# A change to a kernel

A Trainium2 kernel in Tile for eight cores. Each change is traced through the code before it is run; then its result is given, and at the end why.

## The inputs

From the reference program:

~~~python
kernel_name = 'mk_decoder_preln_d1_seqx_r4_d85932'
~~~

The reference program's inputs, by name, type and shape, before any split over the cores:

~~~text
x: bfloat16 [4, 512, 256]
ctx_1024: bfloat16 [4, 64, 256]
L0_attn_query_proj: bfloat16 [16, 16, 256]
L0_attn_key_proj: bfloat16 [16, 16, 256]
L0_attn_value_proj: bfloat16 [16, 64, 256]
L0_attn_output_proj: bfloat16 [256, 16, 64]
L0_xattn_fm_w: bfloat16 [16, 16]
L0_xattn_fm_b: bfloat16 [16]
L0_xattn_fc_w: bfloat16 [256, 512]
L0_xattn_fc_b: bfloat16 [256]
L0_ffn_W_r: bfloat16 [256, 256]
L0_ffn_W_k: bfloat16 [256, 256]
L0_ffn_W_v: bfloat16 [256, 256]
L0_ffn_mu_r: bfloat16 [256]
L0_ffn_mu_k: bfloat16 [256]
~~~

## The kernel

This version passes the check below.

~~~python
import ml_dtypes
import numpy as np
import concourse.bass as bass
from concourse import mybir
from concourse.libnrt import (
    PhysicalAddress,
    get_dma_mask_from_physical,
    logical_to_physical_core_id,
)
F = mybir.ActivationFunctionType
A = mybir.AluOpType
X = mybir.AxisListType.X
BF = mybir.dt.bfloat16
F32 = mybir.dt.float32
HF = mybir.dt.float16
POOL = mybir.EngineType.Pool
B_WO, B_FC, B_WV, B_RK, NB = 0, 8, 12, 14, 22
def input_shard_spec():
    ab = ("core_a", "core_b")
    every = ("core_a", "core_b", "hbm")
    return {
        "x": (ab, None, None),
        "ctx_1024": (ab, None, None),
        "L0_attn_query_proj": (None, "hbm", None),
        "L0_attn_key_proj": ("hbm", None, None),
        "L0_attn_value_proj": ("hbm", None, None),
        "L0_attn_output_proj": (every, None, None),
        "L0_xattn_fc_w": (every, None),
        "L0_ffn_W_r": (every, None),
        "L0_ffn_W_k": (every, None),
        "L0_ffn_W_v": (every, None),
    }
def _peer(arm, rank):
    lg = arm.logical - arm.logical % 8 + rank
    phys = logical_to_physical_core_id(lg % 128, arm.node_id_4, trn_type="TRN2")
    return PhysicalAddress.from_phys(phys), get_dma_mask_from_physical(arm.pa.phys, phys)
def _consts():
    c = np.zeros((128, 128 + 128 + 2 + 8), np.float32)
    i = np.arange(128)
    c[i, i] = 1.0
    c[:, 128:256] = i[:, None] // 16 == i[None, :] // 16
    par = (i // 16) % 2
    c[:, 256] = par == 0
    c[:, 257] = par == 1
    c[:, 258:266] = (i[:, None] // 16 == np.arange(8)[None, :]) / 16.0
    sel = np.zeros((16, 1024), np.float32)
    for h in range(16):
        sel[h, 64 * h : 64 * h + 64] = -1.0
    return c.astype(ml_dtypes.bfloat16), sel.astype(ml_dtypes.bfloat16), np.eye(128, dtype=np.float16)
def kernel(tc, ins, outs):
    nc = tc.nc
    out = outs[0]
    cst_np, sel_np, idh_np = _consts()
    cst_d = nc.inline_tensor(cst_np, name="cst_tab")
    sel_d = nc.inline_tensor(sel_np, name="sel_tab")
    idh_d = nc.inline_tensor(idh_np, name="idh_tab")
    ALL = [list(range(8))]
    with (
        tc.sbuf_pool(name="w", bufs=1) as wp,
        tc.sbuf_pool(name="wk", bufs=2) as kp,
        tc.psum_pool(name="px", bufs=1) as px,
        tc.manual_schedule(),
    ):
        def T(shape, dt, name):
            return wp.tile(shape, dt, name=name)
        xn = T([128, 4, 256], BF, "xn")
        cst = T([128, 266], BF, "cst")
        idh_t = T([128, 128], HF, "idh")
        sel = T([16, 1024], BF, "sel")
        wqk = T([128, 2, 256], BF, "wqk")
        wv = T([128, 4, 256], BF, "wv")
        wn = T([32, NB * 128], HF, "wn")
        wrk = T([32, 2, 256], HF, "wrk")
        mub = T([32, 2, 256], HF, "mub")
        fmw = T([16, 16], BF, "fmw")
        fmb_c = T([16, 1], BF, "fmb_c")
        fmb_r = T([1, 16], BF, "fmb_r")
        fcb = T([1, 256], BF, "fcb")
        ctx2 = T([128, 256], BF, "ctx2")
        xw = T([128, 2, 256], BF, "xw")
        g = T([128, 8, 2, 256], BF, "g")
        win = [T([128, 2, 256], HF, f"win{i}") for i in range(4)]
        all_w = T([128, 8, NB * 32], HF, "all_w")
        mine = T([128, NB * 32], HF, "mine")
        hrecv = T([128, 2], HF, "hrecv")
        hsend = T([128, 2], HF, "hsend")
        eps = T([128, 1], F32, "eps")
        ones = T([1, 128], BF, "ones")
        dum = T([128, 1], F32, "dum")
        zer = T([128, 512], BF, "zer")
        xr = ins["x"][0].rearrange("(t p) d -> p t d", p=128)
        nc.sync.dma_start(out=xn[:, 0:2, :], in_=xr[:, 0:2, :])
        nc.scalar.dma_start(out=xn[:, 2:4, :], in_=xr[:, 2:4, :])
        nc.sync.dma_start(out=wqk[:, 0, :], in_=ins["L0_attn_query_proj"].rearrange("k h d -> h k d"))
        nc.scalar.dma_start(out=wqk[:, 1, :], in_=ins["L0_attn_key_proj"].rearrange("h k d -> (h k) d"))
        nc.sync.dma_start(out=cst[:], in_=cst_d[:, :])
        nc.sync.dma_start(
            out=wv[:],
            in_=ins["L0_attn_value_proj"].rearrange("h v d -> (h v) d").rearrange("(t p) d -> p t d", p=128),
        )
        nc.sync.dma_start(out=idh_t[:], in_=idh_d[:, :])
        nc.gpsimd.dma_start(out=wn[:, 0:1024], in_=ins["L0_attn_output_proj"].rearrange("d h v -> d (h v)"))
        nc.gpsimd.dma_start(out=wn[:, 1024:1536], in_=ins["L0_xattn_fc_w"][:, :])
        nc.gpsimd.dma_start(out=wrk[:, 0, :], in_=ins["L0_ffn_W_r"][:, :])
        nc.gpsimd.dma_start(out=wrk[:, 1, :], in_=ins["L0_ffn_W_k"][:, :])
        nc.gpsimd.dma_start(
            out=mub[:, 0, :], in_=ins["L0_ffn_mu_r"].rearrange("(o p) -> o p", o=1).broadcast_to([32, 256])
        )
        nc.gpsimd.dma_start(
            out=mub[:, 1, :], in_=ins["L0_ffn_mu_k"].rearrange("(o p) -> o p", o=1).broadcast_to([32, 256])
        )
        nc.gpsimd.dma_start(out=wn[:, 1536:1792], in_=ins["L0_ffn_W_v"][:, :])
        nc.sync.dma_start(out=ctx2[0:64, :], in_=ins["ctx_1024"][0])
        nc.sync.dma_start(out=ctx2[64:128, :], in_=ins["ctx_1024"][0])
        nc.sync.dma_start(out=fmw[:], in_=ins["L0_xattn_fm_w"][:, :])
        nc.sync.dma_start(out=fmb_c[:], in_=ins["L0_xattn_fm_b"].rearrange("(p o) -> p o", o=1))
        nc.sync.dma_start(out=fmb_r[:], in_=ins["L0_xattn_fm_b"].rearrange("(o p) -> o p", o=1))
        nc.sync.dma_start(out=fcb[:], in_=ins["L0_xattn_fc_b"].rearrange("(o p) -> o p", o=1))
        nc.sync.dma_start(out=sel[:], in_=sel_d[:, :])
        pid = nc.sync.partition_id()
        half = pid & 1
        nc.sync.dma_start(out=xw[:], in_=ins["x"][0, bass.ds(half * 256, 256), :].rearrange("(t p) d -> p t d", p=128))
        ident = cst[:, 0:128]
        idh = idh_t[:]
        bmask = cst[:, 128:256]
        mk8 = cst[:, 258:266]
        nc.vector.memset(zer[:].bitcast(F32), 0.0)
        nc.vector.memset(eps[:], 1e-5)
        nc.scalar.activation(dum[:], eps[:], F.Abs_reciprocal_sqrt)
        nc.vector.memset(hrecv[:], 0.0)
        nc.vector.memset(ones[:], 1.0)
        nc.vector.memset(g[:].bitcast(F32), 0.0)
        VB = T([128, 8, 2, 33], BF, "VB")
        cc_cm = tc.collective(
            replica_groups=ALL,
            shared_outs=[g[:], hrecv[:], all_w[:]] + [w_[:] for w_ in win],
            sems=8,
        )
        cc = cc_cm.__enter__()
        ps_cm = tc.psum_pool(name="ps", bufs=1)
        pp = ps_cm.__enter__()
        def S(shape=(128, 2, 512), dt=F32, name="s"):
            return pp.tile(list(shape), dt, name=name, tag="s", bufs=3)
        def O(shape=(128, 512), dt=F32, name="o"):
            return pp.tile(list(shape), dt, name=name, tag="o", bufs=1)
        def PX(shape=(128, 512), dt=F32, name="o"):
            return px.tile(list(shape), dt, name=name, tag="x", bufs=1)
        wt = O(name="wt")
        for _ in range(9):
            nc.tensor.matmul(wt[:], zer[:, 0:128], zer[:])
        mv = T([128, 4, 2], F32, "mv")
        rs = T([128, 4], F32, "rs")
        xh = T([128, 4, 256], HF, "xh")
        bn = T([128, 4, 6], F32, "bn")
        wqkT = T([128, 2, 2, 128], HF, "wqkT")
        wvT = T([128, 2, 512], HF, "wvT")
        xT = T([128, 2, 512], HF, "xT")
        tpw = S((128, 2, 2, 128), BF, "tpw")
        for i in range(2):
            for b in range(2):
                nc.tensor.transpose(tpw[:, i, b, :], wqk[:, i, 128 * b : 128 * b + 128], ident)
        for t in range(4):
            nc.vector.bn_stats(bn[:, t, :], xn[:, t, :])
            nc.vector.bn_aggr(mv[:, t, :], bn[:, t, :])
            nc.scalar.activation(rs[:, t : t + 1], mv[:, t, 1:2], F.Abs_reciprocal_sqrt, bias=eps[:])
            if t == 1:
                nc.scalar.copy(wqkT[:], tpw[:])
        tpv = S((128, 2, 512), BF, "tpv")
        for b in range(2):
            for r in range(4):
                nc.tensor.transpose(tpv[:, b, 128 * r : 128 * r + 128], wv[:, r, 128 * b : 128 * b + 128], ident)
        tpx = S((128, 2, 512), HF, "tpx")
        for t in range(4):
            nc.vector.tensor_scalar(
                xh[:, t, :], xn[:, t, :], mv[:, t, 0:1], rs[:, t : t + 1], op0=A.subtract, op1=A.mult
            )
            for b in range(2):
                nc.tensor.transpose(tpx[:, b, 128 * t : 128 * t + 128], xh[:, t, 128 * b : 128 * b + 128], idh)
        nc.scalar.copy(wvT[:], tpv[:])
        nc.vector.tensor_copy(xT[:, 0, :], tpx[:, 0, :])
        nc.scalar.copy(xT[:, 1, :], tpx[:, 1, :])
        mpar = T([128, 2], F32, "mpar")
        nc.vector.tensor_copy(mpar[:], cst[:, 256:258])
        qT = T([128, 512], HF, "qT")
        kM = [T([128, 512], HF, f"kM{i}") for i in range(2)]
        qk = S(name="qk")
        for i in range(2):
            for b in range(2):
                nc.tensor.matmul(qk[:, i, :], wqkT[:, i, b, :], xT[:, b, :], start=b == 0, stop=b == 1)
        nc.scalar.mul(qT[:], qk[:, 0, :], 0.25)
        for c in range(2):
            sl = slice(256 * c, 256 * c + 256)
            nc.vector.tensor_scalar(kM[0][:, sl], qk[:, 1, sl], mpar[:, 0:1], None, op0=A.mult)
        nc.scalar.activation(kM[1][:], qk[:, 1, :], F.Copy, scale=mpar[:, 1:2])
        vN = T([128, 4, 8, 64], HF, "vN")
        def emit_v(t):
            vv = (O if t % 2 == 0 else PX)(name="vv")
            for b in range(2):
                nc.tensor.matmul(
                    vv[:], xT[:, b, 128 * t : 128 * t + 128], wvT[:, b, :], start=b == 0, stop=b == 1
                )
            dst = vN[:, t].rearrange("p h v -> p (h v)")
            if t < 2:
                nc.scalar.copy(dst, vv[:])
            else:
                nc.vector.tensor_copy(dst, vv[:])
        def wsl(blk):
            return all_w[:, :, 32 * blk : 32 * blk + 32]
        WK = T([128, 2, 2, 256], HF, "WK")
        def emit_w_fold():
            wab = wn[:, B_RK * 128 :].rearrange("p (a i c) -> p a i c", a=2, i=2)
            nc.gpsimd.tensor_tensor(wab[:, 0], wrk[:], mub[:], op=A.mult)
            nc.gpsimd.tensor_tensor(wab[:, 1], wrk[:], wab[:, 0], op=A.subtract)
        def emit_w_pack():
            tw = O((128, NB, 32), HF, "tw")
            for j in range(NB):
                nc.tensor.transpose(tw[:, j, :], wn[:, 128 * j : 128 * j + 128], idh[0:32, 0:32])
            nc.scalar.copy(mine[:], tw[:].rearrange("p a b -> p (a b)"))
            cc.remote_dma_broadcast_einops(all_w[:], mine[:], remote_sem=cc.sems[7], repeat="R p f -> S p R f")
        def emit_w_land():
            cc.wait_inc(cc.sems[7], 16, acquire=[all_w[:]])
            for ab in range(2):
                for c in range(2):
                    nc.gpsimd.tensor_copy(
                        WK[:, ab, c, :].rearrange("p (r j) -> p r j", r=8), wsl(B_RK + 4 * ab + 2 + c)
                    )
        BdT = T([128, 128], HF, "BdT")
        bcol = T([128, 2], F32, "bcol")
        KB = T([128, 2, 2, 8, 64], BF, "KB")
        ctxT = T([128, 2, 128], HF, "ctxT")
        KT = T([128, 2, 2, 64], BF, "KT")
        R16 = T([16, 8, 16], BF, "R16")
        FM = T([16, 8, 16], BF, "FM")
        br = T([1, 16, 16], BF, "br")
        def emit_ctx0():
            nc.gpsimd.memset(VB[:], 0.0)
            nc.gpsimd.memset(VB[0:64, :, 0, 32:33], 1.0)
            nc.gpsimd.memset(VB[64:128, :, 1, 32:33], 1.0)
            nc.gpsimd.tensor_copy(R16[:], ident[0:16, 0:16].unsqueeze(1).broadcast_to([16, 8, 16]))
            nc.gpsimd.tensor_copy(FM[:], fmw[:].unsqueeze(1).broadcast_to([16, 8, 16]))
            nc.gpsimd.tensor_copy(br[:], fmb_r[:].unsqueeze(1).broadcast_to([1, 16, 16]))
        def emit_ctx1():
            pc = PX((128, 256), F32, "pc")
            r16 = R16[:].rearrange("p a b -> p (a b)")
            nc.tensor.matmul(pc[:, 0:128], FM[:].rearrange("p a b -> p (a b)"), r16)
            nc.tensor.matmul(pc[:, 128:129], r16, fmb_c[:])
            nc.vector.tensor_tensor(BdT[:], pc[:, 0:128], bmask, op=A.mult)
            nc.vector.tensor_copy(bcol[:, 0:1], pc[:, 128:129])
            nc.vector.tensor_scalar(bcol[:, 1:2], pc[:, 128:129], -1.0, None, op0=A.mult)
            tw = O((128, 2, 128), BF, "tw")
            for b in range(2):
                nc.tensor.transpose(tw[:, b, :], ctx2[:, 128 * b : 128 * b + 128], ident)
            nc.vector.tensor_copy(ctxT[:], tw[:])
        def emit_ctx2():
            zc = PX((128, 512), F32, "zc")
            for b in range(2):
                nc.tensor.matmul(zc[:, 256 + 64 * b : 320 + 64 * b], BdT[:], ctxT[:, b, 0:64])
            for b in range(2):
                zb = zc[:, 128 * b : 128 * b + 128]
                nc.tensor.matmul(zb, ones[:], br[:].rearrange("p a b -> p (a b)")[:, 0:128], start=True, stop=False)
                nc.tensor.matmul(zb, ctxT[:, b, :], BdT[:], start=False, stop=True)
            zk = zc[:, 256:384].rearrange("p (b k) -> p b k", b=2)
            nc.scalar.activation(KT[:, 0], zk, F.Exp, bias=bcol[:, 0:1])
            nc.scalar.activation(KT[:, 1], zk, F.Exp, bias=bcol[:, 1:2], scale=-1.0)
            zv = zc[:, 0:256].rearrange("p (i h e) -> p i h e", i=8, h=2)
            for h in range(2):
                rows = slice(64 * h, 64 * h + 64)
                nc.scalar.activation(VB[rows, :, h, 0:16], zv[rows, :, h, :], F.Exp)
                nc.scalar.activation(VB[rows, :, h, 16:32], zv[rows, :, h, :], F.Exp, scale=-1.0)
        def emit_kb(s):
            for b in range(2):
                nc.gpsimd.tensor_tensor(
                    KB[:, s, b],
                    KT[:, s, b, :].unsqueeze(1).broadcast_to([128, 8, 64]),
                    mk8.unsqueeze(2).broadcast_to([128, 8, 64]),
                    op=A.mult,
                )
        sums = T([128, 8, 4], F32, "sums")
        rec = T([128, 8, 4], F32, "rec")
        nmx = T([128, 8, 4], F32, "nmx")
        vs = T([128, 8, 4, 64], HF, "vs")
        E = [kp.tile([128, 4, 512], HF, name=f"E{i}", tag=f"E{i}", bufs=1) for i in range(3)]
        sc = {}
        def emit_S(gi):
            h, m2 = gi // 2, gi % 2
            rows = slice(32 * (h // 2), 32 * (h // 2) + 32)
            sc[gi] = S(name="sc")
            for j in range(2):
                m = 2 * m2 + j
                nc.tensor.matmul(sc[gi][:, j, :], kM[h % 2][rows, 128 * m : 128 * m + 128], qT[rows, :])
        def emit_max(gi):
            h, m2 = gi // 2, gi % 2
            nc.vector.tensor_reduce(nmx[:, h, 2 * m2 : 2 * m2 + 2], sc[gi][:], op=A.max, axis=X, negate=True)
        def emit_exp(gi):
            h, m2 = gi // 2, gi % 2
            for j in range(2):
                m = 2 * m2 + j
                nc.scalar.activation(
                    E[h % 3][:, m, :], sc[gi][:, j, :], F.Exp, bias=nmx[:, h, m : m + 1],
                    accum_out=sums[:, h, m : m + 1],
                )
        def emit_vs(h, eng, ms=slice(0, 4)):
            n = ms.stop - ms.start
            nc.vector.reciprocal(rec[:, h, ms], sums[:, h, ms])
            eng.tensor_tensor(
                vs[:, h, ms], vN[:, ms, h, :], rec[:, h, ms].unsqueeze(2).broadcast_to([128, n, 64]), op=A.mult
            )
        po = [None]
        def emit_AV(h, ms=(0, 1, 2, 3)):
            hi = h % 2
            if hi == 0 and ms[0] == 0:
                po[0] = O(name="po")
            for m in ms:
                nc.tensor.matmul(
                    po[0][64 * hi : 64 * hi + 64, :], vs[:, h, m, :], E[h % 3][:, m, :], start=m == 0, stop=m == 3
                )
        def emit_send(i):
            oT = kp.tile([128, 512], HF, name="oT")
            if i < 3:
                nc.vector.tensor_copy(oT[:], po[0][:])
            else:
                nc.vector.tensor_copy(oT[:, 0:256], po[0][:, 0:256])
                nc.scalar.copy(oT[:, 256:512], po[0][:, 256:512])
            for arm in tc.SwitchCoreId([POOL]):
                me = arm.logical % 8
                q = me % 2
                pa, mask = _peer(arm, me ^ 1)
                assert mask == 0xFFFF
                cc.remote_dma_fused(
                    [
                        bass.RemoteDMATransfer(
                            dma_engine_mask=mk,
                            src=oT[:, 256 * hf : 256 * hf + 256],
                            dst=bass.Dst(win[i][:, q, :], rid=to.rid, pnc=to.pnc, write_sem=cc.sems[i].sem),
                        )
                        for mk, hf, to in ((0x00FF, 1 - q, pa), (0xFF00, q, arm.pa))
                    ]
                )
        def emit_recv(i):
            cc.wait_inc(cc.sems[i], 16, acquire=[win[i][:]])
        emit_w_fold()
        emit_ctx0()
        emit_S(0)
        emit_S(1)
        emit_max(0)
        emit_v(0)
        emit_v(1)
        emit_exp(0)
        emit_max(1)
        emit_S(2)
        emit_exp(1)
        emit_max(2)
        emit_v(2)
        emit_v(3)
        emit_w_pack()
        for gi in range(2, 16):
            h = gi // 2
            if gi + 1 < 16:
                emit_S(gi + 1)
            if gi == 15:
                emit_vs(7, nc.vector, slice(0, 2))
            if gi % 2 == 0:
                emit_vs(h - 1, nc.gpsimd if h != 7 else nc.vector)
            emit_exp(gi)
            if gi + 1 < 16:
                emit_max(gi + 1)
            if gi % 2 == 0:
                emit_AV(h - 1)
                if h % 2 == 0:
                    emit_send(h // 2 - 1)
            if gi == 15:
                emit_AV(7, (0, 1))
            if gi == 4:
                emit_ctx1()
            elif gi == 6:
                emit_w_land()
                emit_ctx2()
                emit_kb(0)
            elif gi == 8:
                emit_kb(1)
            if gi == 10:
                emit_recv(0)
            elif gi == 14:
                emit_recv(1)
        emit_vs(7, nc.vector, slice(2, 4))
        nc.scalar.activation(dum[:], sums[:, 7, 3:4], F.Abs_reciprocal_sqrt)
        emit_AV(7, (2, 3))
        emit_send(3)
        emit_recv(2)
        emit_recv(3)
        x1 = px.tile([128, 2, 256], F32, name="x1", tag="x", bufs=1)
        for t in range(2):
            nc.tensor.matmul(x1[:, t, :], ident, xw[:, t, :], start=t == 0, stop=False, skip_group_check=True)
        for i in range(4):
            for t in (1, 0):
                for q in range(2):
                    nc.tensor.matmul(
                        x1[:, t, :].rearrange("p (r j) -> p r j", r=8),
                        win[i][:, q, 128 * t : 128 * t + 128], wsl(B_WO + 4 * q + i),
                        start=False, stop=(i == 3 and q == 1), skip_group_check=True,
                    )
        ps_cm.__exit__(None, None, None)
        pq_cm = tc.psum_pool(name="pq", bufs=1)
        pq = pq_cm.__enter__()
        def S2(shape, dt, name):
            return pq.tile(list(shape), dt, name=name, tag="s2", bufs=2)
        def O2(shape, dt, name):
            return pq.tile(list(shape), dt, name=name, tag="o2", bufs=3)
        TT = (1, 0)
        def layernorm(dst):
            mv_ = kp.tile([128, 2, 2], F32, name="mvp")
            rs_ = kp.tile([128, 2], F32, name="rsp")
            bn_ = kp.tile([128, 2, 6], F32, name="bnp")
            for t in TT:
                nc.vector.bn_stats(bn_[:, t, :], x1[:, t, :])
                nc.vector.bn_aggr(mv_[:, t, :], bn_[:, t, :])
                nc.scalar.activation(rs_[:, t : t + 1], mv_[:, t, 1:2], F.Abs_reciprocal_sqrt, bias=eps[:])
            for t in TT:
                nc.vector.tensor_scalar(
                    dst[t][:], x1[:, t, :], mv_[:, t, 0:1], rs_[:, t : t + 1], op0=A.subtract, op1=A.mult
                )
            return rs_
        xq = [T([128, 256], HF, f"xq{t}") for t in range(2)]
        rs2 = layernorm(xq)
        nc.scalar.activation(dum[:], rs2[:, 0:1], F.Exp, scale=-1.0)
        Q, sn, st, mxT, ET, u = {}, {}, {}, {}, {}, {}
        qTt = {}
        for t in TT:
            tq = O2((128, 2, 128), HF, "tq")
            for b in range(2):
                nc.tensor.transpose(tq[:, b, :], xq[t][:, 128 * b : 128 * b + 128], idh)
            qTt[t] = kp.tile([128, 2, 128], HF, name="qTt")
            nc.vector.tensor_copy(qTt[t][:], tq[:])
        for t in TT:
            zq = O2((128, 2, 128), F32, "zq")
            nc.tensor.matmul(zq[:].rearrange("p a b -> p (a b)"), BdT[:], qTt[t][:].rearrange("p a b -> p (a b)"))
            Q[t] = kp.tile([128, 2, 2, 128], BF, name="Q")
            nc.scalar.activation(Q[t][:, 0], zq[:], F.Exp, bias=bcol[:, 0:1])
            nc.scalar.activation(Q[t][:, 1], zq[:], F.Exp, bias=bcol[:, 1:2], scale=-1.0)
            sn[t] = S2((128, 2, 512), F32, "sn")
            for b in range(2):
                for s in range(2):
                    nc.tensor.matmul(
                        sn[t][:, b, :], Q[t][:, s, b, :], KB[:, s, b].rearrange("p h k -> p (h k)"),
                        start=s == 0, stop=s == 1,
                    )
        mx = {}
        for t in TT:
            mx[t] = kp.tile([128, 16], BF, name="mx")
            nc.vector.tensor_reduce(mx[t][:], sn[t][:].rearrange("p b (h k) -> p (b h) k", k=64), op=A.max, axis=X)
            tm = O2((16, 128), BF, "tm")
            nc.tensor.transpose(tm[:], mx[t][:], ident)
            mxT[t] = kp.tile([16, 128], BF, name="mxT")
            nc.scalar.copy(mxT[t][:], tm[:])
            st[t] = S2((128, 8, 128), F32, "st")
            for i in range(8):
                b, c = i // 4, 128 * (i % 4)
                for s in range(2):
                    nc.tensor.matmul(
                        st[t][:, i, :], KB[:, s, b].rearrange("p h k -> p (h k)")[:, c : c + 128], Q[t][:, s, b, :],
                        start=s == 0, stop=False,
                    )
                nc.tensor.matmul(st[t][:, i, :], sel[:, 128 * i : 128 * i + 128], mxT[t][:], start=False, stop=True)
            ET[t] = kp.tile([128, 8, 128], BF, name="ET")
            nc.scalar.activation(ET[t][:], st[t][:], F.Exp)
        for t in TT:
            u = S2((128, 2, 512), F32, "u")
            for i in range(8):
                c = 66 * (i % 4)
                nc.tensor.matmul(
                    u[:, i // 4, c : c + 66], ET[t][:, i, :], VB[:, i].rearrange("p h f -> p (h f)"),
                    start=True, stop=True, skip_group_check=True,
                )
            ru = kp.tile([128, 2, 8], F32, name="ru")
            ob = kp.tile([128, 2, 8, 32], BF, name="ob")
            uv = u[:, :, 0:264].rearrange("p b (h f) -> p b h f", f=33)
            nc.vector.reciprocal(ru[:], uv[:, :, :, 32])
            for b in range(2):
                nc.vector.tensor_tensor(
                    ob[:, b], uv[:, b, :, 0:32], ru[:, b].unsqueeze(2).broadcast_to([128, 8, 32]), op=A.mult
                )
            to = O2((128, 4, 128), BF, "to")
            obf = ob[:].rearrange("p b h f -> p (b h f)")
            for c in range(4):
                nc.tensor.transpose(to[:, c, :], obf[:, 128 * c : 128 * c + 128], ident)
            oTt = kp.tile([128, 4, 128], BF, name="oTt")
            nc.vector.tensor_copy(oTt[:], to[:])
            nc.tensor.matmul(x1[:, t, :], ones[:], fcb[:], start=False, stop=False, skip_group_check=True)
            for c in range(4):
                nc.tensor.matmul(
                    x1[:, t, :].rearrange("p (r j) -> p r j", r=8), oTt[:, c, :], wsl(B_FC + c),
                    start=False, stop=c == 3, skip_group_check=True,
                )
        nc.scalar.activation(dum[:], ET[0][:, 0, 0:1], F.Abs_reciprocal_sqrt, bias=eps[:])
        rs3 = layernorm(xq)
        nc.scalar.activation(dum[:], rs3[:, 0:1], F.Tanh)
        xp = T([128, 2, 257], HF, "xp")
        for t in TT:
            tq = O2((128, 2, 128), HF, "tq")
            for b in range(2):
                nc.tensor.transpose(tq[:, b, :], xq[t][:, 128 * b : 128 * b + 128], idh)
            nc.vector.tensor_copy(xp[:, :, 1 + 128 * t : 129 + 128 * t], tq[:])
            if t == 1:
                nc.vector.tensor_copy(hsend[:], tq[:, :, 127])
                for arm in tc.SwitchCoreId([POOL]):
                    me = arm.logical % 8
                    if me % 2 == 0:
                        pa, mask = _peer(arm, me ^ 1)
                        cc.remote_dma(
                            hrecv[:], hsend[:], remote_sem=cc.sems[4], pid=pa.pnc, routing_id=pa.rid,
                            dma_engine_mask=mask,
                        )
                    else:
                        cc.wait_inc(cc.sems[4], 16, acquire=[hrecv[:]])
        nc.vector.tensor_copy(xp[:, :, 0], hrecv[:])
        y = T([128, 2, 256], BF, "y")
        kt = S2((128, 2, 2, 128), F32, "kt")
        rn = S2((128, 2, 256), F32, "rn")
        for t in TT:
            cur = slice(1 + 128 * t, 129 + 128 * t)
            prv = slice(128 * t, 128 + 128 * t)
            for d in range(2):
                n = 0
                for ab, sl in ((0, cur), (1, prv)):
                    for c in range(2):
                        nc.tensor.matmul(
                            kt[:, t, d, :], WK[:, ab, c, 128 * d : 128 * d + 128], xp[:, c, sl],
                            start=n == 0, stop=n == 3,
                        )
                        n += 1
            n = 0
            for ab, sl in ((0, cur), (1, prv)):
                for c in range(2):
                    nc.tensor.matmul(
                        rn[:, t, :].rearrange("p (r j) -> p r j", r=8), xp[:, c, sl], wsl(B_RK + 4 * ab + c),
                        start=n == 0, stop=n == 3,
                    )
                    n += 1
            kr = kp.tile([128, 2, 128], F32, name="kr")
            nc.scalar.activation(kr[:], kt[:, t], F.Relu, scale=0.5**0.5)
            ka = kp.tile([128, 2, 128], BF, name="ka")
            nc.scalar.activation(ka[:], kr[:], F.Square)
            th = kp.tile([128, 256], F32, name="th")
            nc.scalar.activation(th[:], rn[:, t, :], F.Tanh, scale=0.5)
            kv = O2((128, 256), F32, "kv")
            for d in range(2):
                nc.tensor.matmul(
                    kv[:].rearrange("p (r j) -> p r j", r=8), ka[:, d, :], wsl(B_WV + d), start=d == 0, stop=d == 1
                )
            tmp = kp.tile([128, 256], F32, name="tmp")
            nc.vector.scalar_tensor_tensor(tmp[:], th[:], 1.0, kv[:], op0=A.add, op1=A.mult)
            nc.vector.tensor_tensor(y[:, t, :], tmp[:], x1[:, t, :], op=A.add)
            for arm in tc.SwitchCoreId([POOL]):
                me = arm.logical % 8
                pa, mask = _peer(arm, 0)
                cc.remote_dma(
                    g[:, me, t, :], y[:, t, :], remote_sem=cc.sems[5 + t], pid=pa.pnc, routing_id=pa.rid,
                    dma_engine_mask=mask,
                )
        for t in TT:
            for arm in tc.SwitchCoreId([POOL]):
                me = arm.logical % 8
                if me == 0:
                    tot = 0
                    for r in range(8):
                        src, _ = _peer(arm, r)
                        tot += bin(get_dma_mask_from_physical(src.phys, arm.pa.phys)).count("1")
                    cc.wait_inc(cc.sems[5 + t], tot, acquire=[g[:, :, t, :]])
            nc.sync.dma_start(
                out=out.rearrange("b (h t p) d -> p (b h) t d", h=2, p=128)[:, :, t, :], in_=g[:, :, t, :]
            )
        pq_cm.__exit__(None, None, None)
        cc_cm.__exit__(None, None, None)
~~~

## The check

Each version is built for the chip and then run in the instruction-level simulator with its race detector on. The run must end, and the outputs must be finite and agree with the reference within bounds. A version can fail by a data race, a semaphore race, a deadlock, NaN or inf, wrong values, a read of memory that it has not written, or a refusal by the build. The simulator fills memory that was never written with NaN and refuses most reads of bytes that still belong to an earlier tile. Tile gives a tile its slot at its first write; tiles of one tag take their slots in the order in which the code first writes them, while other ready work may be reordered; a deadlock over slots is found when the kernel is built.

## Change 1, to the kernel above

~~~diff
--- before.py
+++ after.py
@@ -35,14 +35,15 @@
     phys = logical_to_physical_core_id(lg % 128, arm.node_id_4, trn_type="TRN2")
     return PhysicalAddress.from_phys(phys), get_dma_mask_from_physical(arm.pa.phys, phys)
 def _consts():
-    c = np.zeros((128, 128 + 128 + 2 + 8), np.float32)
+    c = np.zeros((128, 128 + 128 + 2 + 4 + 1), np.float32)
     i = np.arange(128)
     c[i, i] = 1.0
     c[:, 128:256] = i[:, None] // 16 == i[None, :] // 16
     par = (i // 16) % 2
     c[:, 256] = par == 0
     c[:, 257] = par == 1
-    c[:, 258:266] = (i[:, None] // 16 == np.arange(8)[None, :]) / 16.0
+    c[:, 258:262] = ((i[:, None] // 16) % 4 == np.arange(4)[None, :]) / 16.0
+    c[:, 262] = np.where(i < 64, 1.0, -1.0)
     sel = np.zeros((16, 1024), np.float32)
     for h in range(16):
         sel[h, 64 * h : 64 * h + 64] = -1.0
@@ -64,7 +65,7 @@
         def T(shape, dt, name):
             return wp.tile(shape, dt, name=name)
         xn = T([128, 4, 256], BF, "xn")
-        cst = T([128, 266], BF, "cst")
+        cst = T([128, 263], BF, "cst")
         idh_t = T([128, 128], HF, "idh")
         sel = T([16, 1024], BF, "sel")
         wqk = T([128, 2, 256], BF, "wqk")
@@ -91,14 +92,14 @@
         xr = ins["x"][0].rearrange("(t p) d -> p t d", p=128)
         nc.sync.dma_start(out=xn[:, 0:2, :], in_=xr[:, 0:2, :])
         nc.scalar.dma_start(out=xn[:, 2:4, :], in_=xr[:, 2:4, :])
+        nc.sync.dma_start(out=cst[:], in_=cst_d[:, :])
+        nc.scalar.dma_start(out=wqk[:, 1, :], in_=ins["L0_attn_key_proj"].rearrange("h k d -> (h k) d"))
         nc.sync.dma_start(out=wqk[:, 0, :], in_=ins["L0_attn_query_proj"].rearrange("k h d -> h k d"))
-        nc.scalar.dma_start(out=wqk[:, 1, :], in_=ins["L0_attn_key_proj"].rearrange("h k d -> (h k) d"))
-        nc.sync.dma_start(out=cst[:], in_=cst_d[:, :])
+        nc.sync.dma_start(out=idh_t[:], in_=idh_d[:, :])
         nc.sync.dma_start(
             out=wv[:],
             in_=ins["L0_attn_value_proj"].rearrange("h v d -> (h v) d").rearrange("(t p) d -> p t d", p=128),
         )
-        nc.sync.dma_start(out=idh_t[:], in_=idh_d[:, :])
         nc.gpsimd.dma_start(out=wn[:, 0:1024], in_=ins["L0_attn_output_proj"].rearrange("d h v -> d (h v)"))
         nc.gpsimd.dma_start(out=wn[:, 1024:1536], in_=ins["L0_xattn_fc_w"][:, :])
         nc.gpsimd.dma_start(out=wrk[:, 0, :], in_=ins["L0_ffn_W_r"][:, :])
@@ -123,13 +124,12 @@
         ident = cst[:, 0:128]
         idh = idh_t[:]
         bmask = cst[:, 128:256]
-        mk8 = cst[:, 258:266]
+        mk4 = cst[:, 258:262]
         nc.vector.memset(zer[:].bitcast(F32), 0.0)
         nc.vector.memset(eps[:], 1e-5)
         nc.scalar.activation(dum[:], eps[:], F.Abs_reciprocal_sqrt)
         nc.vector.memset(hrecv[:], 0.0)
         nc.vector.memset(ones[:], 1.0)
-        nc.vector.memset(g[:].bitcast(F32), 0.0)
         VB = T([128, 8, 2, 33], BF, "VB")
         cc_cm = tc.collective(
             replica_groups=ALL,
@@ -145,9 +145,11 @@
             return pp.tile(list(shape), dt, name=name, tag="o", bufs=1)
         def PX(shape=(128, 512), dt=F32, name="o"):
             return px.tile(list(shape), dt, name=name, tag="x", bufs=1)
-        wt = O(name="wt")
-        for _ in range(9):
-            nc.tensor.matmul(wt[:], zer[:, 0:128], zer[:])
+        wt = PX(name="wt")
+        def warm(n):
+            for _ in range(n):
+                nc.tensor.matmul(wt[:], zer[:, 0:128], zer[:])
+        warm(6)
         mv = T([128, 4, 2], F32, "mv")
         rs = T([128, 4], F32, "rs")
         xh = T([128, 4, 256], HF, "xh")
@@ -155,32 +157,45 @@
         wqkT = T([128, 2, 2, 128], HF, "wqkT")
         wvT = T([128, 2, 512], HF, "wvT")
         xT = T([128, 2, 512], HF, "xT")
-        tpw = S((128, 2, 2, 128), BF, "tpw")
-        for i in range(2):
-            for b in range(2):
-                nc.tensor.transpose(tpw[:, i, b, :], wqk[:, i, 128 * b : 128 * b + 128], ident)
-        for t in range(4):
+        def stats(t):
             nc.vector.bn_stats(bn[:, t, :], xn[:, t, :])
+        def aggr(t):
             nc.vector.bn_aggr(mv[:, t, :], bn[:, t, :])
             nc.scalar.activation(rs[:, t : t + 1], mv[:, t, 1:2], F.Abs_reciprocal_sqrt, bias=eps[:])
-            if t == 1:
-                nc.scalar.copy(wqkT[:], tpw[:])
+        tpx = S((128, 2, 512), HF, "tpx")
+        def apply(t):
+            nc.vector.tensor_scalar(
+                xh[:, t, :], xn[:, t, :], mv[:, t, 0:1], rs[:, t : t + 1], op0=A.subtract, op1=A.mult
+            )
+            for b in range(2):
+                nc.tensor.transpose(tpx[:, b, 128 * t : 128 * t + 128], xh[:, t, 128 * b : 128 * b + 128], idh)
+        tpw = S((128, 2, 2, 128), BF, "tpw")
+        for i in (1, 0):
+            for b in range(2):
+                nc.tensor.transpose(tpw[:, i, b, :], wqk[:, i, 128 * b : 128 * b + 128], ident)
+        stats(0)
+        stats(1)
+        aggr(0)
+        stats(2)
+        aggr(1)
+        nc.scalar.copy(wqkT[:], tpw[:])
+        stats(3)
+        aggr(2)
+        apply(0)
+        aggr(3)
+        nc.scalar.activation(dum[:], rs[:, 3:4], F.Exp, scale=-1.0)
+        apply(1)
+        apply(2)
+        warm(2)
+        apply(3)
+        nc.vector.tensor_copy(xT[:, 0, :], tpx[:, 0, :])
+        nc.scalar.copy(xT[:, 1, :], tpx[:, 1, :])
+        mpar = T([128, 2], F32, "mpar")
+        nc.vector.tensor_copy(mpar[:], cst[:, 256:258])
         tpv = S((128, 2, 512), BF, "tpv")
         for b in range(2):
             for r in range(4):
                 nc.tensor.transpose(tpv[:, b, 128 * r : 128 * r + 128], wv[:, r, 128 * b : 128 * b + 128], ident)
-        tpx = S((128, 2, 512), HF, "tpx")
-        for t in range(4):
-            nc.vector.tensor_scalar(
-                xh[:, t, :], xn[:, t, :], mv[:, t, 0:1], rs[:, t : t + 1], op0=A.subtract, op1=A.mult
-            )
-            for b in range(2):
-                nc.tensor.transpose(tpx[:, b, 128 * t : 128 * t + 128], xh[:, t, 128 * b : 128 * b + 128], idh)
-        nc.scalar.copy(wvT[:], tpv[:])
-        nc.vector.tensor_copy(xT[:, 0, :], tpx[:, 0, :])
-        nc.scalar.copy(xT[:, 1, :], tpx[:, 1, :])
-        mpar = T([128, 2], F32, "mpar")
-        nc.vector.tensor_copy(mpar[:], cst[:, 256:258])
         qT = T([128, 512], HF, "qT")
         kM = [T([128, 512], HF, f"kM{i}") for i in range(2)]
         qk = S(name="qk")
@@ -188,9 +203,9 @@
             for b in range(2):
                 nc.tensor.matmul(qk[:, i, :], wqkT[:, i, b, :], xT[:, b, :], start=b == 0, stop=b == 1)
         nc.scalar.mul(qT[:], qk[:, 0, :], 0.25)
-        for c in range(2):
-            sl = slice(256 * c, 256 * c + 256)
-            nc.vector.tensor_scalar(kM[0][:, sl], qk[:, 1, sl], mpar[:, 0:1], None, op0=A.mult)
+        nc.vector.tensor_scalar(kM[0][:], qk[:, 1, :], mpar[:, 0:1], None, op0=A.mult)
+        nc.scalar.copy(wvT[:, 0, :], tpv[:, 0, :])
+        nc.vector.tensor_copy(wvT[:, 1, :], tpv[:, 1, :])
         nc.scalar.activation(kM[1][:], qk[:, 1, :], F.Copy, scale=mpar[:, 1:2])
         vN = T([128, 4, 8, 64], HF, "vN")
         def emit_v(t):
@@ -212,7 +227,7 @@
             nc.gpsimd.tensor_tensor(wab[:, 0], wrk[:], mub[:], op=A.mult)
             nc.gpsimd.tensor_tensor(wab[:, 1], wrk[:], wab[:, 0], op=A.subtract)
         def emit_w_pack():
-            tw = O((128, NB, 32), HF, "tw")
+            tw = PX((128, NB, 32), HF, "tw")
             for j in range(NB):
                 nc.tensor.transpose(tw[:, j, :], wn[:, 128 * j : 128 * j + 128], idh[0:32, 0:32])
             nc.scalar.copy(mine[:], tw[:].rearrange("p a b -> p (a b)"))
@@ -224,15 +239,17 @@
                     nc.gpsimd.tensor_copy(
                         WK[:, ab, c, :].rearrange("p (r j) -> p r j", r=8), wsl(B_RK + 4 * ab + 2 + c)
                     )
-        BdT = T([128, 128], HF, "BdT")
-        bcol = T([128, 2], F32, "bcol")
-        KB = T([128, 2, 2, 8, 64], BF, "KB")
+        B2 = T([128, 2, 2, 64], HF, "B2")
+        bcol = T([128, 1], F32, "bcol")
+        sgn = T([128, 1], F32, "sgn")
+        KB = T([128, 4, 4, 64], BF, "KB")
         ctxT = T([128, 2, 128], HF, "ctxT")
-        KT = T([128, 2, 2, 64], BF, "KT")
+        KT = T([128, 4, 64], BF, "KT")
         R16 = T([16, 8, 16], BF, "R16")
         FM = T([16, 8, 16], BF, "FM")
         br = T([1, 16, 16], BF, "br")
         def emit_ctx0():
+            nc.gpsimd.tensor_copy(sgn[:], cst[:, 262:263])
             nc.gpsimd.memset(VB[:], 0.0)
             nc.gpsimd.memset(VB[0:64, :, 0, 32:33], 1.0)
             nc.gpsimd.memset(VB[64:128, :, 1, 32:33], 1.0)
@@ -244,37 +261,42 @@
             r16 = R16[:].rearrange("p a b -> p (a b)")
             nc.tensor.matmul(pc[:, 0:128], FM[:].rearrange("p a b -> p (a b)"), r16)
             nc.tensor.matmul(pc[:, 128:129], r16, fmb_c[:])
-            nc.vector.tensor_tensor(BdT[:], pc[:, 0:128], bmask, op=A.mult)
-            nc.vector.tensor_copy(bcol[:, 0:1], pc[:, 128:129])
-            nc.vector.tensor_scalar(bcol[:, 1:2], pc[:, 128:129], -1.0, None, op0=A.mult)
-            tw = O((128, 2, 128), BF, "tw")
+            for s in range(2):
+                nc.vector.scalar_tensor_tensor(
+                    B2[:, :, s, :], pc[:, 0:128].rearrange("p (g e) -> p g e", g=2), 1.0 - 2 * s,
+                    bmask.rearrange("p (g e) -> p g e", g=2), op0=A.mult, op1=A.mult,
+                )
+            nc.vector.tensor_tensor(bcol[:], pc[:, 128:129], sgn[:], op=A.mult)
+            tw = PX((128, 2, 128), BF, "tw")
             for b in range(2):
                 nc.tensor.transpose(tw[:, b, :], ctx2[:, 128 * b : 128 * b + 128], ident)
             nc.vector.tensor_copy(ctxT[:], tw[:])
         def emit_ctx2():
             zc = PX((128, 512), F32, "zc")
-            for b in range(2):
-                nc.tensor.matmul(zc[:, 256 + 64 * b : 320 + 64 * b], BdT[:], ctxT[:, b, 0:64])
+            for gq in range(4):
+                nc.tensor.matmul(
+                    zc[:, 256 + 64 * gq : 320 + 64 * gq], B2[:, gq % 2].rearrange("p s e -> p (s e)"),
+                    ctxT[:, gq // 2, 0:64],
+                )
             for b in range(2):
                 zb = zc[:, 128 * b : 128 * b + 128]
                 nc.tensor.matmul(zb, ones[:], br[:].rearrange("p a b -> p (a b)")[:, 0:128], start=True, stop=False)
-                nc.tensor.matmul(zb, ctxT[:, b, :], BdT[:], start=False, stop=True)
-            zk = zc[:, 256:384].rearrange("p (b k) -> p b k", b=2)
-            nc.scalar.activation(KT[:, 0], zk, F.Exp, bias=bcol[:, 0:1])
-            nc.scalar.activation(KT[:, 1], zk, F.Exp, bias=bcol[:, 1:2], scale=-1.0)
+                nc.tensor.matmul(
+                    zb.rearrange("p (g e) -> p g e", g=2), ctxT[:, b, :], B2[:, :, 0, :], start=False, stop=True
+                )
+            nc.scalar.activation(KT[:].rearrange("p g k -> p (g k)"), zc[:, 256:512], F.Exp, bias=bcol[:])
             zv = zc[:, 0:256].rearrange("p (i h e) -> p i h e", i=8, h=2)
             for h in range(2):
                 rows = slice(64 * h, 64 * h + 64)
                 nc.scalar.activation(VB[rows, :, h, 0:16], zv[rows, :, h, :], F.Exp)
                 nc.scalar.activation(VB[rows, :, h, 16:32], zv[rows, :, h, :], F.Exp, scale=-1.0)
-        def emit_kb(s):
-            for b in range(2):
-                nc.gpsimd.tensor_tensor(
-                    KB[:, s, b],
-                    KT[:, s, b, :].unsqueeze(1).broadcast_to([128, 8, 64]),
-                    mk8.unsqueeze(2).broadcast_to([128, 8, 64]),
-                    op=A.mult,
-                )
+        def emit_kb(gq):
+            nc.gpsimd.tensor_tensor(
+                KB[:, gq],
+                KT[:, gq, :].unsqueeze(1).broadcast_to([128, 4, 64]),
+                mk4.unsqueeze(2).broadcast_to([128, 4, 64]),
+                op=A.mult,
+            )
         sums = T([128, 8, 4], F32, "sums")
         rec = T([128, 8, 4], F32, "rec")
         nmx = T([128, 8, 4], F32, "nmx")
@@ -341,45 +363,47 @@
         emit_w_fold()
         emit_ctx0()
         emit_S(0)
+        emit_max(0)
         emit_S(1)
-        emit_max(0)
+        emit_max(1)
         emit_v(0)
         emit_v(1)
-        emit_exp(0)
-        emit_max(1)
-        emit_S(2)
-        emit_exp(1)
-        emit_max(2)
-        emit_v(2)
-        emit_v(3)
-        emit_w_pack()
-        for gi in range(2, 16):
+        for gi in range(16):
             h = gi // 2
-            if gi + 1 < 16:
-                emit_S(gi + 1)
+            if gi + 2 < 16:
+                emit_S(gi + 2)
             if gi == 15:
                 emit_vs(7, nc.vector, slice(0, 2))
-            if gi % 2 == 0:
+            if gi % 2 == 0 and h > 0:
                 emit_vs(h - 1, nc.gpsimd if h != 7 else nc.vector)
+            if gi % 4 == 1 and gi > 1:
+                emit_send(h // 2 - 1)
             emit_exp(gi)
-            if gi + 1 < 16:
-                emit_max(gi + 1)
-            if gi % 2 == 0:
+            if gi + 2 < 16:
+                emit_max(gi + 2)
+            if gi % 2 == 0 and h > 0:
                 emit_AV(h - 1)
-                if h % 2 == 0:
-                    emit_send(h // 2 - 1)
             if gi == 15:
                 emit_AV(7, (0, 1))
-            if gi == 4:
+            if gi == 0:
+                emit_v(2)
+                emit_v(3)
+            elif gi == 1:
+                emit_w_pack()
+            elif gi == 3:
                 emit_ctx1()
             elif gi == 6:
+                emit_ctx2()
+            elif gi == 7:
+                emit_kb(0)
+                emit_kb(1)
+            elif gi == 9:
+                emit_kb(2)
+                emit_kb(3)
+            elif gi == 10:
+                emit_recv(0)
+            elif gi == 11:
                 emit_w_land()
-                emit_ctx2()
-                emit_kb(0)
-            elif gi == 8:
-                emit_kb(1)
-            if gi == 10:
-                emit_recv(0)
             elif gi == 14:
                 emit_recv(1)
         emit_vs(7, nc.vector, slice(2, 4))
@@ -405,7 +429,11 @@
         def S2(shape, dt, name):
             return pq.tile(list(shape), dt, name=name, tag="s2", bufs=2)
         def O2(shape, dt, name):
-            return pq.tile(list(shape), dt, name=name, tag="o2", bufs=3)
+            return pq.tile(list(shape), dt, name=name, tag="o2", bufs=2)
+        wt2 = pq.tile([128, 512], F32, name="wt2", tag="wt2", bufs=1)
+        def warm2(n):
+            for _ in range(n):
+                nc.tensor.matmul(wt2[:], zer[:, 0:128], zer[:])
         TT = (1, 0)
         def layernorm(dst):
             mv_ = kp.tile([128, 2, 2], F32, name="mvp")
@@ -423,8 +451,8 @@
         xq = [T([128, 256], HF, f"xq{t}") for t in range(2)]
         rs2 = layernorm(xq)
         nc.scalar.activation(dum[:], rs2[:, 0:1], F.Exp, scale=-1.0)
-        Q, sn, st, mxT, ET, u = {}, {}, {}, {}, {}, {}
-        qTt = {}
+        Q, sn, st, mxT, ET, mx, qTt = {}, {}, {}, {}, {}, {}, {}
+        warm2(6)
         for t in TT:
             tq = O2((128, 2, 128), HF, "tq")
             for b in range(2):
@@ -432,35 +460,37 @@
             qTt[t] = kp.tile([128, 2, 128], HF, name="qTt")
             nc.vector.tensor_copy(qTt[t][:], tq[:])
         for t in TT:
-            zq = O2((128, 2, 128), F32, "zq")
-            nc.tensor.matmul(zq[:].rearrange("p a b -> p (a b)"), BdT[:], qTt[t][:].rearrange("p a b -> p (a b)"))
-            Q[t] = kp.tile([128, 2, 2, 128], BF, name="Q")
-            nc.scalar.activation(Q[t][:, 0], zq[:], F.Exp, bias=bcol[:, 0:1])
-            nc.scalar.activation(Q[t][:, 1], zq[:], F.Exp, bias=bcol[:, 1:2], scale=-1.0)
-            sn[t] = S2((128, 2, 512), F32, "sn")
-            for b in range(2):
-                for s in range(2):
-                    nc.tensor.matmul(
-                        sn[t][:, b, :], Q[t][:, s, b, :], KB[:, s, b].rearrange("p h k -> p (h k)"),
-                        start=s == 0, stop=s == 1,
-                    )
-        mx = {}
-        for t in TT:
+            zq = O2((128, 4, 128), F32, "zq")
+            for gq in range(4):
+                nc.tensor.matmul(zq[:, gq, :], B2[:, gq % 2].rearrange("p s e -> p (s e)"), qTt[t][:, gq // 2, :])
+            Q[t] = kp.tile([128, 4, 128], BF, name="Q")
+            nc.scalar.activation(Q[t][:], zq[:], F.Exp, bias=bcol[:])
+        warm2(1)
+        for t in TT:
+            sn[t] = S2((128, 4, 256), F32, "sn")
+            for gq in range(4):
+                nc.tensor.matmul(sn[t][:, gq, :], Q[t][:, gq, :], KB[:, gq].rearrange("p h k -> p (h k)"))
+            nc.tensor.matmul(x1[:, t, :], ones[:], fcb[:], start=False, stop=False, skip_group_check=True)
             mx[t] = kp.tile([128, 16], BF, name="mx")
-            nc.vector.tensor_reduce(mx[t][:], sn[t][:].rearrange("p b (h k) -> p (b h) k", k=64), op=A.max, axis=X)
+            nc.vector.tensor_reduce(mx[t][:], sn[t][:].rearrange("p g (h k) -> p (g h) k", k=64), op=A.max, axis=X)
+        warm2(4)
+        for t in TT:
+            st[t] = S2((128, 8, 128), F32, "st")
+            for i in range(8):
+                c = 128 * (i % 2)
+                nc.tensor.matmul(
+                    st[t][:, i, :], KB[:, i // 2].rearrange("p h k -> p (h k)")[:, c : c + 128], Q[t][:, i // 2, :],
+                    start=i % 4 == 0, stop=False, skip_group_check=True,
+                )
             tm = O2((16, 128), BF, "tm")
             nc.tensor.transpose(tm[:], mx[t][:], ident)
             mxT[t] = kp.tile([16, 128], BF, name="mxT")
             nc.scalar.copy(mxT[t][:], tm[:])
-            st[t] = S2((128, 8, 128), F32, "st")
             for i in range(8):
-                b, c = i // 4, 128 * (i % 4)
-                for s in range(2):
-                    nc.tensor.matmul(
-                        st[t][:, i, :], KB[:, s, b].rearrange("p h k -> p (h k)")[:, c : c + 128], Q[t][:, s, b, :],
-                        start=s == 0, stop=False,
-                    )
-                nc.tensor.matmul(st[t][:, i, :], sel[:, 128 * i : 128 * i + 128], mxT[t][:], start=False, stop=True)
+                nc.tensor.matmul(
+                    st[t][:, i, :], sel[:, 128 * i : 128 * i + 128], mxT[t][:], start=False, stop=True,
+                    skip_group_check=True,
+                )
             ET[t] = kp.tile([128, 8, 128], BF, name="ET")
             nc.scalar.activation(ET[t][:], st[t][:], F.Exp)
         for t in TT:
@@ -475,17 +505,16 @@
             ob = kp.tile([128, 2, 8, 32], BF, name="ob")
             uv = u[:, :, 0:264].rearrange("p b (h f) -> p b h f", f=33)
             nc.vector.reciprocal(ru[:], uv[:, :, :, 32])
-            for b in range(2):
-                nc.vector.tensor_tensor(
-                    ob[:, b], uv[:, b, :, 0:32], ru[:, b].unsqueeze(2).broadcast_to([128, 8, 32]), op=A.mult
-                )
+            nc.vector.tensor_tensor(
+                ob[:], uv[:, :, :, 0:32], ru[:].unsqueeze(3).broadcast_to([128, 2, 8, 32]), op=A.mult
+            )
+            warm2(2)
             to = O2((128, 4, 128), BF, "to")
             obf = ob[:].rearrange("p b h f -> p (b h f)")
             for c in range(4):
                 nc.tensor.transpose(to[:, c, :], obf[:, 128 * c : 128 * c + 128], ident)
             oTt = kp.tile([128, 4, 128], BF, name="oTt")
             nc.vector.tensor_copy(oTt[:], to[:])
-            nc.tensor.matmul(x1[:, t, :], ones[:], fcb[:], start=False, stop=False, skip_group_check=True)
             for c in range(4):
                 nc.tensor.matmul(
                     x1[:, t, :].rearrange("p (r j) -> p r j", r=8), oTt[:, c, :], wsl(B_FC + c),
@@ -495,6 +524,7 @@
         rs3 = layernorm(xq)
         nc.scalar.activation(dum[:], rs3[:, 0:1], F.Tanh)
         xp = T([128, 2, 257], HF, "xp")
+        warm2(6)
         for t in TT:
             tq = O2((128, 2, 128), HF, "tq")
             for b in range(2):
@@ -558,7 +588,7 @@
                     dma_engine_mask=mask,
                 )
         for t in TT:
-            for arm in tc.SwitchCoreId([POOL]):
+            for arm in tc.SwitchCoreId([POOL, mybir.EngineType.SP]):
                 me = arm.logical % 8
                 if me == 0:
                     tot = 0
@@ -566,8 +596,8 @@
                         src, _ = _peer(arm, r)
                         tot += bin(get_dma_mask_from_physical(src.phys, arm.pa.phys)).count("1")
                     cc.wait_inc(cc.sems[5 + t], tot, acquire=[g[:, :, t, :]])
-            nc.sync.dma_start(
-                out=out.rearrange("b (h t p) d -> p (b h) t d", h=2, p=128)[:, :, t, :], in_=g[:, :, t, :]
-            )
+                    nc.sync.dma_start(
+                        out=out.rearrange("b (h t p) d -> p (b h) t d", h=2, p=128)[:, :, t, :], in_=g[:, :, t, :]
+                    )
         pq_cm.__exit__(None, None, None)
         cc_cm.__exit__(None, None, None)
~~~

### Trace

1. Hunks in order.
 - `cst`: 266 to 263 columns (`mk4` 258:262, sign at 262).
 - Load DMAs are reordered; the `g` memset is dropped.
 - `wt` moves from tag "o" to "x", with `warm`.
 - The prologue is reordered: `tpx`, `tpw`, `tpv`, `wvT`, `kM[0]`.
 - Both `tw` tiles move to `PX`.
 - `BdT` becomes `B2`; `bcol` is one column; `sgn` is new; `KB` and `KT` are regrouped by `gq`.
 - The score pipeline runs two ahead, and sends, `ctx` and `w_land` move.
 - "o2" goes from 3 to 2 buffers and `wt2` is added.
 - The `zq`, `sn`, `st` and `ob` bodies change; the `fcb` matmul moves.
 - The output DMA goes inside the core-0 arm, with SP in the switch.

2. Constants. 128+128+2+4+1 = 263, equal to the tile width. The sign read `cst[:, 262:263]` is the last column, at byte 524, a multiple of 2, so bf16 alignment holds. `bmask` and `mpar` columns keep their places.

3. Tag "s": 3 buffers of 2 banks. First writes in code order are `tpw`, `tpx`, `tpv`, `qk`, `sc0`, `sc1`, `sc2`; `tpx` is declared earlier but written only in `apply(0)`. `qk` reuses `tpw`, freed by `nc.scalar.copy(wqkT[:], tpw[:])`. `sc0` reuses `tpx`, freed by the two `xT` copies. `sc1` reuses `tpv`; does anything free it before `emit_S(1)`? Yes: the `wvT` copies stand right after `kM[0]`. `sc2`, at gi=0, reuses `qk`, freed by `qT`, `kM[0]` and `kM[1]`, all earlier.

4. Loop steady state. At gi, `emit_S(gi + 2)` needs the slot of `sc[gi-1]`; `emit_exp(gi-1)` was emitted a trip before, and its `nmx` comes from `emit_max(gi-1)`, emitted two trips before that. gi=0: S(2), exp(0), max(2). gi=8: S(10) takes `sc[7]`'s slot after exp(7). gi=13 emits S(15); gi=14 and 15 emit none. No instruction waits on a later one on its own queue.

5. Tag "o", one bank: `vv0`, `vv2`, then `po`. `vv2` is written at gi=0 after the scalar copy of `vv0`; `po` at gi=2 after the vector copy of `vv2`. Is `po[0]` still the intended pair when the send is delayed? gi=5 sends 0 after AV(1) at gi=4, and AV(2) opens a new `po` only at gi=6. gi=9 sends 1 (AV(3) at 8); gi=13 sends 2 (AV(5) at 12); AV(6) at 14 follows. Send 3 is unchanged. The pairing is right.

6. Tag "x", one bank: `wt`, `vv1`, `vv3`, `tw`, `pc`, `tw`, `zc`, `x1`. The second `warm(2)` precedes `emit_v(1)`, so `wt` is finished before the next tile. In `emit_ctx1` the second `tw` waits for the DVE reads of `pc`; those reads (`B2`, `bcol`) are emitted before it and need only `bmask` and `sgn`. Closed.

7. GpSimd waits: the broadcast is at gi=1, send(0) at 5, recv(0) at 10, `emit_w_land` at 11, recv(1) at 14. Every core sends before the matching wait. `vs(0)` at gi=2 needs all of `vN`; `emit_v(2)` and `emit_v(3)` stand at gi=0. `WK` is first read in the last phase and `wsl` after the loop.

8. Feature map. `B2[:, g, s, :]` holds plus or minus the masked block for 64 features. As stationary `(s e)`, output partitions 0:64 are +z and 64:128 are -z. `pc[:, 128]` is the bias at p%16, and `sgn` flips the upper half; 64 is a multiple of 16, so the indices agree. `KT[:, gq, :]` covers heads 4gq..4gq+3, and `mk4` picks (p//16)%4 in both halves. Contracting 128 partitions gives the sum the old `s` loop formed. The `scalar_tensor_tensor` has one PSUM input (`pc`) and one SBUF input, and the Trainium skill's PSUM page permits one PSUM tensor on VectorE.

9. `zc`: 256 + 4×64 = 512 columns, one bank. Each K matmul completes before the two V groups, whose pairs run start then stop in turn; no open partial sum is cleared. The value product uses `B2[:, :, 0, :]`, which equals old `BdT`.

10. Second-phase banks: "s2" 2×2, "o2" 2×1, `wt2` 1, `x1` 1: exactly 8. `zq` is 4×128×4 = 2048 bytes, one bank; `sn` and `st` are 4096 each. "o2" order: tq, tq, zq, zq, tm, tm, to, to, tq, tq, kv, kv. `zq` for t=1 waits for the copy of the first `tq`, emitted earlier; `tm` for t=1 waits for the Exp of its `zq`, also earlier.

11. `st` with `start=i % 4 == 0`: does i=1 add to stale data? 4×128 floats fill one bank, so i=0 clears bits across bank 0 and i=4 across bank 1. The Trainium skill's PSUM page says a matmul without that flag overwrites where the bit is clear. Hence i=1..3 and 5..7 overwrite, and only afterwards do the eight `sel` matmuls add. `tm` and `wt2` lie in other banks. The order i matches: gq=i//2, c=128*(i%2) is heads 2i and 2i+1, the heads `sel[:, 128*i : 128*i + 128]` selects and `VB[:, i]` holds.

12. The early `fcb` matmul adds into `x1`. The first `layernorm` reads both halves earlier in program order; the next reads come after the FC matmuls. Bits in `x1` remain set from its own group, so it accumulates. Each half receives it once.

13. `ob`: three free dims [2,8,32] with steps 512, 33, 1, within the three-dim patterns of `tensor_tensor`. `ru[:].unsqueeze(3)` matches the shape. Only `uv` and `ru` are read, one of them in PSUM.

14. `g` without memset: core 0 alone reads it. Senders write `g[:, me, t, :]` for me 0..7, and the wait `cc.sems[5 + t]` acquires `g[:, :, t, :]` before the DMA. On other cores the DMA is gone, so no unwritten byte is read. Is the DMA ordered behind the POOL wait when issued by SP in the arm? The acquire names the very bytes it reads, so the tracked dependency orders them. `win` and `all_w` are likewise never locally written before remote arrival. Other cores now leave `out` unwritten; they formerly stored `g`'s zeros there, which could not match a reference, so their copies cannot have been compared. How a check collects them is not printed.

15. Weighing. No ring of slots, no stale read and no cleared partial sum emerged. The riskiest new access is the SP read of `g` inside the arm; `acquire=[g[:, :, t, :]]` closes it. Next is `st`'s shared clear, closed by `start=i % 4 == 0` with bank-sized groups. The forecast is a pass; the residual doubt is the two-engine switch.

Verdict before the run: it passes the check (chance of passing: 80 in 100).

### Result

The version passed the check.

## Why change 1 passed

A near version deadlocked:

~~~text
concourse.bass_interp.DeadlockException: Deadlock detected!
Tile tw_356 (needed by I-357, InstMatmult from kernel.py::272) is waiting for a slot of tag 'o' of pool 'ps' (bufs=1); all of that tag's slots are held by po_339.
If the tiles on a line above must be live at the same time, raise bufs= for their tag or give some of them another tag.
Core 0, ins I-358, InstMatmult from kernel.py::272 deadlocked waiting for instruction I-357, InstMatmult from kernel.py::272 to start in instruction I-358
Core 0, ins I-359, InstTensorCopy from kernel.py::273 deadlocked waiting for instruction I-357, InstMatmult from kernel.py::272 to complete in instruction I-359
[cut]
~~~

From that version to this one:

~~~diff
--- before.py
+++ after.py
@@ -228,5 +228,5 @@
             nc.gpsimd.tensor_tensor(wab[:, 1], wrk[:], wab[:, 0], op=A.subtract)
         def emit_w_pack():
-            tw = O((128, NB, 32), HF, "tw")
+            tw = PX((128, NB, 32), HF, "tw")
             for j in range(NB):
                 nc.tensor.transpose(tw[:, j, :], wn[:, 128 * j : 128 * j + 128], idh[0:32, 0:32])
@@ -268,5 +268,5 @@
                 )
             nc.vector.tensor_tensor(bcol[:], pc[:, 128:129], sgn[:], op=A.mult)
-            tw = O((128, 2, 128), BF, "tw")
+            tw = PX((128, 2, 128), BF, "tw")
             for b in range(2):
                 nc.tensor.transpose(tw[:, b, :], ctx2[:, 128 * b : 128 * b + 128], ident)
~~~

The easiest place to break is tag "o", with `bufs=1`, now that the send comes later. `emit_AV(0)` opens `po` at gi=2, `emit_AV(1)` completes it at gi=4, and `emit_send(0)` reads it at gi=5. `emit_ctx1` runs at gi=3, inside that span.

The line that holds is `tw = PX((128, 2, 128), BF, "tw")` in `emit_ctx1`. In tag "x", `tw` waits only for `pc`, whose readers (`B2`, `bcol`) are emitted before it.

The near version had `O(...)` there. Its message says `tw_356` needs the slot held by `po_339`. I-357 and I-358, then the copy I-359, fit the two transposes and `nc.vector.tensor_copy(ctxT[:], tw[:])`. Those transposes stand ahead of `emit_AV(1)` in the tensor order, and the slot is freed only after the copy of `po` at gi=5, so nothing can move.

The deciding rule comes from the message: one slot, held by a live tile, blocks the next tile of its tag. `emit_w_pack` at gi=1 precedes `po`, and its tile fitted in "o" in the near version: `po_339`, which comes after it in the tag's order, holds the slot in the message.

In the kernel before the change, `emit_send(h // 2 - 1)` at gi=4 stood before `emit_ctx1()` at gi=4, so `po` was already released.

On a chip. No chip run of this version is shown, and a pass in the simulator leaves that open.

The trace in hindsight. The forecast was right. Steps 5 and 6 decided it: `po` alone remains in "o" from gi=2, and both `tw` tiles sit in "x". Step 5 did not say that a `tw` in "o" at gi=3 would block, and step 15 ranked the SP read of `g` as riskiest instead.

Step 7 is false at "GpSimd waits": `cc.wait_inc` by default executes nothing on Pool; later accesses to the acquired buffers wait. Step 7 is also false at "`wsl` after the loop": `emit_w_land` itself reads `wsl` at gi=11, and those copies are what wait for `all_w`. Step 14 is false at "the POOL wait" for the same reason, though its closing through `acquire=[g[:, :, t, :]]` is correct. Its remark on how other cores' `out` is collected rested on unprinted lines.

The pass settles, for the checker, the doubt about the two-engine switch.

To carry over. When a change delays the reader that frees a one-slot PSUM tag, check every other tile of that tag first written between the holder's first write and that reader, and whether its writer precedes the holder's remaining writes on the same engine.
